# A change to a kernel

A Trainium2 kernel in raw Bass. Each change is traced through the code before it is run; then its result is given, and at the end why.

## The inputs

The reference program's inputs, by name, type and shape:

~~~text
L0_attn_x: float32 [8, 1024, 256]
L0_attn_W_dt: float32 [256, 256]
L0_attn_b_dt: float32 [256]
L0_attn_W_B: float32 [8, 256]
L0_attn_W_C: float32 [8, 256]
L0_attn_A_log: float32 [256, 8]
L0_attn_D_param: float32 [256]
L0_ffn_gate_w: float32 [15, 256]
L0_ffn_fc1_w: float32 [15, 512, 256]
L0_ffn_fc1_b: float32 [15, 512]
L0_ffn_geglu_mult: float32 [15, 256]
L0_ffn_fc2_w: float32 [15, 256, 256]
L0_ffn_fc2_b: float32 [15, 256]
L0_ffn_s_fc1_w: float32 [1024, 256]
L0_ffn_s_fc1_b: float32 [1024]
L0_ffn_s_geglu_mult: float32 [512]
L0_ffn_s_fc2_w: float32 [256, 512]
L0_ffn_s_fc2_b: float32 [256]
~~~

## The kernel

This version passes the check below. Parts that the changes do not touch are left out, as marked.

~~~python
from contextlib import ExitStack
import concourse.bass as bass
from concourse import mybir
F32 = mybir.dt.float32
I32 = mybir.dt.int32
U32 = mybir.dt.uint32
BF16 = mybir.dt.bfloat16
ALU = mybir.AluOpType
ACT = mybir.ActivationFunctionType
AX = mybir.AxisListType
ds = bass.ds
P = 128
# ... lines 13 to 19 left out
SEG = 10
TOPK = 3
SLOTS = 4
SLOTS_LOG = 2
class Memory:
    pass
def model_kernel(nc, x, W_dt_t, b_dt, W_bc_t, A_log, D_param, gate_t, fc1_t, fc1_b, mult_t, fc2_t,
                 fc2_b, s_fc1_t, s_fc1_b, s_mult, s_fc2_t, s_fc2_b, out):
    NB, T, D = x.shape
    N = A_log.shape[1]
    E, F = mult_t.shape[1], mult_t.shape[0]
    FS = s_mult.shape[0]
    TOK = NB * T
    TILES = TOK // P
    KD = D // P
    XT = TOK * TOPK // P + E
# ... lines 36 to 40 left out
    GT = 4
    GROUPS = TILES // GT
# ... lines 43 to 46 left out
    x_skip = nc.dram_tensor("x_skip", (TOK, D), F32, kind="Internal").ap()
# ... lines 48 to 54 stand in the diff
            return ctx.enter_context(nc.sbuf_tensor(name, shape, dt))
        phase_sems = []
        phase_no = [0]
        def sem(name):
# ... lines 59 to 64 stand in the diff
            if not isinstance(count, int) or count > 0:
                eng.wait_ge(signal, count)
# ... lines 67 to 87 left out
        def sems(name, n=2):
            return [sem(f"{name}{i}") for i in range(n)]
        bank = ctx.enter_context(nc.psum_tensor("bank", [P, 8, 512], F32))
        arena_x = sb("arena_x", [P, KD * TOK])
        arena_dt = sb("arena_dt", [P, KD * TOK])
        xT = arena_x[:, :].rearrange("p (k t) -> p k t", k=KD)
        dtT = arena_dt[:, :].rearrange("p (k t) -> p k t", k=KD)
        w1 = arena_dt[:, 0:KD * E * 2 * F].rearrange("p (k e f) -> p k (e f)", k=KD, e=E)
        w2 = arena_x[:, 0:KD * E * D].rearrange("p (k e f) -> p k (e f)", k=KD, e=E)
        b1 = arena_x[:, KD * E * D:KD * E * D + E * 2 * F]
        ident = sb("ident", [P, P])
        ones = sb("ones", [P, P])
        minus_half = sb("minus_half", [P, 1])
        half = sb("half", [P, 8])
        expert_no = sb("expert_no", [P, E])
        out_of_bounds = sb("out_of_bounds", [P, 1], I32)
        KS = FS // P
        GN = GT * P
# ... lines 106 to 108 left out
        def shared_expert(phase_sb, weights, g0, n, to, summed_up=None):
            sh = Memory()
            def sb(name, shape):
                return phase_sb(f"{name}_from{g0}", shape)
# ... lines 113 to 117 left out
            sglu = [sb(f"sglu{s}", [P, KS, GN]) for s in range(2)]
# ... lines 119 to 227 left out
        with ExitStack() as part:
            def sb(name, shape, dt=F32):
                return part.enter_context(nc.sbuf_tensor(name, shape, dt))
# ... lines 231 to 237 left out
            def sb(name, shape, dt=F32):
                return weights_part.enter_context(nc.sbuf_tensor(name, shape, dt))
# ... lines 240 to 245 left out
            def sb(name, shape, dt=F32):
                return load_part.enter_context(nc.sbuf_tensor(name, shape, dt))
            CH = GT * P
# ... lines 249 to 501 left out
            def sb(name, shape, dt=F32):
                return fast_part.enter_context(nc.sbuf_tensor(name, shape, dt))
# ... lines 504 to 765 left out
            with nc.If(rescaled > 0):
                nc.all_engine_barrier()
                scan_part = ExitStack()
                def sb(name, shape, dt=F32):
                    return scan_part.enter_context(nc.sbuf_tensor(name, shape, dt))
# ... lines 771 to 926 left out
                def sb(name, shape, dt=F32):
                    return turn_part.enter_context(nc.sbuf_tensor(name, shape, dt))
# ... lines 929 to 933 left out
                with nc.Block() as block:
                    @block.sync
                    def _(sp):
# ... lines 937 to 944 left out
                    def _(act):
# ... lines 946 to 950 left out
                    def _(pe):
# ... lines 952 to 959 left out
                    def _(dve):
                        def body(i):
# ... lines 962 to 964 left out
                            dve.tensor_tensor(x2[:], xs[:], bank[:, 0, 0:D], ALU.add).then_inc(x2_made, 1)
# ... lines 966 to 968 left out
        with ExitStack() as part:
# ... lines 970 to 978 stand in the diff
                              sb("sb2", [P, D]))
            sw1, sb1, sw2, sb2 = shared_weights
# ... lines 981 to 986 stand in the diff
                   for c in range(2)]
            left = KD * E * 2 * F
# ... lines 989 to 1000 left out
            best_f = [sb(f"best_f{c}", [P, GT, TOPK]) for c in range(2)]
# ... lines 1002 to 1004 left out
            CHOSEN = GT * TOPK * E
            def chosen_like(at):
                return arena_x[:, at:at + CHOSEN].rearrange("p (i k e) -> p i k e", i=GT, k=TOPK)
            chosen = [chosen_like(spare + c * CHOSEN) for c in range(2)]
            one_row = chosen_like(spare + 2 * CHOSEN)
# ... lines 1010 to 1012 left out
            taken = [arena_x[:, spare + c * GT * E:spare + (c + 1) * GT * E].rearrange("p (i e) -> p i e", i=GT)
# ... lines 1014 to 1044 stand in the diff
            st_made, ag_made, ep_made, mean_turned, rs_made, off_made, xn2_made, xn2_turned, xnT_made = [sem(n) for n in (
                "st_made", "ag_made", "ep_made", "mean_turned", "rs_made", "off_made", "xn2_made", "xn2_turned",
                "xnT_made")]
            logits_done, logitT_made, logits_turned, logits_kept, best_made, at_made, index_made = [sem(n) for n in (
                "logits_done", "logitT_made", "logits_turned", "logits_kept", "best_made", "at_made", "index_made")]
            chosen_made, taken_made, seen_made, ranked, rank_read, row_step, rows_made = [sem(n) for n in (
# ... lines 1051 to 1072 stand in the diff
                def _(sp):
# ... lines 1074 to 1088 left out
                    with nc.allow_non_contiguous_dma(reason="small constants, once"):
                        sp.dma_start(sb1[:], s_fc1_b.rearrange("(k p) -> p k", p=P)).then_inc(s_loaded, 16)
# ... lines 1091 to 1098 stand in the diff
                        for g in routed_at(q):
# ... lines 1100 to 1112 left out
                def _(pool):
                    def rstds(g):
# ... lines 1115 to 1117 left out
                        pool.tensor_scalar(rstd[c][:], meanvar[c][:, :, 1], EPS, None, ALU.add).then_inc(ep_made, 1)
# ... lines 1119 to 1121 left out
                        pool.tensor_tensor(rstd[c][:], rstd[c][:], minus_half[:].to_broadcast([P, GT]), ALU.pow)\
                            .then_inc(rs_made, 1)
# ... lines 1124 to 1166 stand in the diff
                        pe.wait_ge(xn2_made, g + 1)
# ... lines 1168 to 1180 left out
                    def turn_logits(g):
                        pe.wait_ge(logitT_made, g + 1)
                        for i in range(GT):
# ... lines 1184 to 1196 stand in the diff
                        pe.wait_ge(xnT_made, group_of[j] + 1)
# ... lines 1198 to 1207 left out
                    def fc2(j, p):
                        pe.wait_ge(glu_made, KS * (j + 1))
                        wait(pe, acc_made, 2 * j + p)
                        for i in range(2):
                            for k in range(KS):
                                last = pe.matmul(bank[:, 6, i * D:(i + 1) * D],
                                                 sglu[j % 2][:, k, (2 * p + i) * P:(2 * p + i + 1) * P], sw2[:, k, :],
                                                 start=(k == 0), stop=(k == KS - 1))
# ... lines 1216 to 1221 stand in the diff
                        for g in routed_at(q - 1):
                            logits(g)
# ... lines 1224 to 1230 stand in the diff
                            pe.wait_ge(s_scaled, 1)
                        if 0 <= q < SLOTS_ALL:
# ... lines 1233 to 1242 stand in the diff
                    w2_rows = fc2_t.rearrange("(k p) e d -> p k (e d)", p=P)
                    b1_row, b2_row = fc1_b.rearrange("e f -> (e f)"), fc2_b.rearrange("e d -> (e d)")
# ... lines 1245 to 1269 left out
                    def load_b1(m):
                        at = ds(m * B1P, B1P)
                        act.dma_start(b1[:, at], b1_row[at].partition_broadcast(P)).then_inc(w_loaded, 16)
                    act.preload_act_table_set("gelu_and_others")
                    for q in range(FIRST, LAST):
# ... lines 1275 to 1283 left out
                        for g in routed_at(q + 1):
                            normalise(g)
# ... lines 1286 to 1293 stand in the diff
                            for s in range(2):
# ... lines 1295 to 1298 left out
                        if q == turn_slot(GROUPS - 1) + 5:
                            act.wait_ge(logits_turned, GROUPS)
                            act.wait_ge(ranked, GROUPS)
                            act.wait_ge(rows_made, GROUPS)
                            load_b1(3)
                    act.preload_act_table_set("exp_and_others")
# ... lines 1305 to 1310 stand in the diff
                    def measure(g):
# ... lines 1312 to 1319 left out
                    def three_best(g):
                        dve.wait_ge(logits_turned, g + 1)
                        here = slice(g * GT, (g + 1) * GT)
# ... lines 1323 to 1332 left out
                    def choose(g):
                        s, here = g % 2, slice(g * GT, (g + 1) * GT)
                        dve.wait_ge(at_made, g + 1)
# ... lines 1336 to 1342 stand in the diff
                        dve.wait_ge(chosen_made, g + 1)
# ... lines 1344 to 1347 left out
                        for i in range(GT):
                            wait(dve, seen_made, GT * g + i)
# ... lines 1350 to 1373 stand in the diff
                        s = j % 2
# ... lines 1375 to 1377 left out
                    def add_out(j, p):
                        dve.wait_ge(bias_in, j + 1)
                        dve.wait_ge(o_done, 2 * j + p + 1)
                        dve.tensor_tensor(xm[j % 2][:, 2 * p:2 * p + 2, :], xm[j % 2][:, 2 * p:2 * p + 2, :],
                                          bank[:, 6, :].rearrange("p (i d) -> p i d", i=2), ALU.add).then_inc(acc_made, 1)
                    def scale_w2(m):
                        k, e0, e1 = m // 2, (0, EH)[m % 2], (EH, E)[m % 2]
                        rows_k = w2[:, k, :].rearrange("p (e d) -> p e d", e=E)[:, e0:e1, :]
                        dve.tensor_tensor(rows_k, rows_k, wmul[:, k, e0:e1].unsqueeze(2).to_broadcast([P, e1 - e0, D]),
                                          ALU.mult).then_inc(w_scaled, 1)
                    n = [0]
                    def table(ins):
                        ins.then_inc(table_step, 1)
# ... lines 1391 to 1398 stand in the diff
                        table(dve.tensor_tensor_scan(tiles_to[:], ones[:, 0:E], n_tiles[:], 0.0, ALU.mult, ALU.add))
# ... lines 1400 to 1415 stand in the diff
                        if q == 0:
# ... lines 1417 to 1419 left out
                        for g in routed_at(q - 2):
# ... lines 1421 to 1426 stand in the diff
                            dve.wait_ge(logits_kept, GROUPS)
                            dve.wait_ge(index_made, GROUPS)
                            dve.tensor_tensor(ek[:], all_best[:], all_best[:, :, 0:1].to_broadcast([P, TILES, TOPK]),
                                              ALU.subtract).then_inc(shift_made, 1)
                            dve.tensor_tensor(here, here, all_best[:, :, 0:1].to_broadcast([P, TILES, E]), ALU.subtract)\
                               .then_inc(shift_made, 1)
                        if 0 <= q < SLOTS_ALL:
                            glu(q)
# ... lines 1435 to 1440 stand in the diff
                            if g + 3 < GROUPS:
# ... lines 1442 to 1450 stand in the diff
                    table(dve.tensor_tensor(ek[:], ek[:], z_sum[:].unsqueeze(2).to_broadcast([P, TILES, TOPK]), ALU.mult))
                    table(dve.tensor_reduce(s_sum[:], ek[:], AX.X, ALU.add))
# ... lines 1453 to 1467 stand in the diff
            act_g = [sb(f"act_g{s}", [P, F]) for s in range(2)]
            glu = [sb(f"glu{s}", [P, F]) for s in range(2)]
            gluT = [sb(f"gluT{s}", [P, F // P, P]) for s in range(2)]
# ... lines 1471 to 1480 stand in the diff
                                          "glu_turned", "gluT_made", "ye_done", "ye_made")]
# ... lines 1482 to 1501 stand in the diff
                        pool.wait_ge(ye_made, j + 1)
# ... lines 1503 to 1509 stand in the diff
                        gather(j)
                    for j in range(XT):
# ... lines 1512 to 1516 left out
                    for c in range(NB4):
                        pool.wait_ge(ye_stored[c], 16 * (XT // NB4))
                @block.tensor
                def _(pe):
                    for s in range(2):
# ... lines 1522 to 1532 stand in the diff
# ... lines 1533 to 1561 left out
# ... lines 1562 to 1567 stand in the diff
                    for j in range(XT):
# ... lines 1569 to 1579 left out
                def _(act):
# ... lines 1581 to 1607 left out
                def _(dve):
                    dve.wait_ge(owners_turned, 1)
                    dve.tensor_scalar(exp_f[:].rearrange("o (q s) -> o s q", s=2), bank[0:1, 2:4, 0:XT // 2], float(E - 1), None,
# ... lines 1611 to 1624 stand in the diff
                        e_no = dve.value_load(tile_expert[0:1, ds(j, 1)], min_val=0, max_val=E - 1)
                        dve.wait_ge(h_done, j + 1)
                        wait(dve, glu_made, j - 1)
                        dve.tensor_tensor(hid[s][:], bank[:, 2 + s, :], b1[:, ds(e_no * (2 * F), 2 * F)],
                                          ALU.add).then_inc(hid_made, 1)
                    def gate_glu(c, j):
# ... lines 1631 to 1634 left out
                        dve.tensor_tensor(glu[s][:], hid[s][:, 0:F], act_g[s][:], ALU.mult).then_inc(glu_made, 1)
                    def take_y(c, it, j):
# ... lines 1637 to 1639 left out
# ... lines 1640 to 1645 stand in the diff
                        if not isinstance(j, int) or j + 1 < XT:
# ... lines 1647 to 1655 left out
            def sb(name, shape, dt=F32):
                return part.enter_context(nc.sbuf_tensor(name, shape, dt))
# ... lines 1658 to 1670 left out
            def place(g):
                return order.index(g)
# ... lines 1673 to 1675 left out
            with nc.Block() as block:
                @block.sync
                def _(sp):
# ... lines 1679 to 1796 left out
    shape = a["L0_attn_x"].shape
# ... lines 1798 to 1801 left out
~~~

## The check

Each version is built for the chip and then run in the instruction-level simulator with its race detector on. The run must end, and the outputs must be finite and agree with the reference within bounds. A version can fail by a data race, a semaphore race, a deadlock, NaN or inf, wrong values, a read of memory that it has not written, or a refusal by the build. The simulator fills memory that was never written with NaN and refuses most reads of bytes that still belong to an earlier tile.

## Change 1, to the kernel above

~~~diff
--- before.py
+++ after.py
@@ -48,7 +48,6 @@
     x_mid = nc.dram_tensor("x_mid", (TOK, D), F32, kind="Internal").ap()
     x_norm = nc.dram_tensor("x_norm", (TOK, D), F32, kind="Internal").ap()
     bc_rows = nc.dram_tensor("bc_rows", (2 * N, TOK), F32, kind="Internal").ap()
-    row_table = nc.dram_tensor("row_table", ((E + 1) * TILES * P, 1), F32, kind="Internal").ap()
     choice_out = nc.dram_tensor("choice_out", (TOK * SLOTS + XT * P, D), F32, kind="Internal").ap()
     with ExitStack() as ctx:
         def sb(name, shape, dt=F32):
@@ -59,6 +58,7 @@
             phase_sems.append(nc.alloc_semaphore(f"{name}_of{phase_no[0]}"))
             return phase_sems[-1]
         passed = ctx.enter_context(nc.semaphore("passed"))
+        late_loaded = ctx.enter_context(nc.semaphore("late_loaded"))
         def settle(eng):
             eng.sem_inc(passed, 1)
         def wait(eng, signal, count):
@@ -970,9 +970,8 @@
             def sb(name, shape, dt=F32):
                 return part.enter_context(nc.sbuf_tensor(name, shape, dt))
             weight = sb("weight", [P, TILES, TOPK])
-            row_i = sb("row_i", [P, TILES, TOPK], I32)
+            ids = sb("ids", [P, XT], I32)
             tile_expert = sb("tile_expert", [1, XT], I32)
-            tile_row = sb("tile_row", [P, 2], I32)
             owner = sb("owner", [P, 2])
             b2 = sb("b2", [P, E * D])
             shared_weights = (sb("sw1", [P, KD, 2 * FS]), sb("sb1", [P, 2 * KS]), sb("sw2", [P, KS, D]),
@@ -981,6 +980,8 @@
             route_part = ExitStack()
             def sb(name, shape, dt=F32):
                 return route_part.enter_context(nc.sbuf_tensor(name, shape, dt))
+            W1N, W2N = 8, 4
+            W1P, W2P, B1P = E * 2 * F // W1N, E * D // W2N, E * 2 * F // 4
             late, GD = KD * E * D, GT * D
             x2 = [arena_x[:, late + c * GD:late + (c + 1) * GD].rearrange("p (i d) -> p i d", i=GT) for c in range(4)]
             xn2 = [arena_x[:, late + (4 + c) * GD:late + (5 + c) * GD].rearrange("p (i d) -> p i d", i=GT)
@@ -1014,31 +1015,56 @@
                      for c in range(2)]
             assert spare + 2 * GT * E <= late + E * 2 * F
             seen = [sb(f"seen{c}", [P, GT, E]) for c in range(2)]
-            row_f = sb("row_f", [P, GT, E])
             picked = sb("picked", [P, GT, TOPK])
             ek = weight
             z_sum = sb("z_sum", [P, TILES])
             s_sum = z_sum
-            first_row = sb("first_row", [P, E])
-            ints = sb("ints", [P, TILES * TOPK], I32)
-            choice_i = ints[:].rearrange("p (i k) -> p i k", k=TOPK)
-            choice_all = sb("choice_all", [P, TILES, TOPK])
+            ints = sb("ints", [P, XT], I32)
+            choice_all = sb("choice_all", [P, TILES * TOPK])
             step_f = sb("step_f", [P, TILES])
             two_f = sb("two_f", [P, 2])
             counted = sb("counted", [P, E])
             n_tiles = sb("n_tiles", [P, E])
             tiles_to = sb("tiles_to", [P, E])
             past = sb("past", [P, 2, E])
-            skipped = sb("skipped", [P, 2, E])
-            tiles_ahead = sb("tiles_ahead", [P, 2])
-            tile_row_f = sb("tile_row_f", [P, 2])
             xm = [sb(f"xm{c}", [P, GT, D]) for c in range(2)]
             sgel = sb("sgel", [P, GN])
             sglu = [sb(f"sglu{c}", [P, KS, GN]) for c in range(2)]
             smul = sb("smul", [P, KS])
             wmul = sb("wmul", [P, KD, E])
-            RPP = (E + 1) * TILES // P
-            junk = sglu[1][:].rearrange("p k t -> p (k t)")[:, 0:RPP * P]
+            GK, RING_COLS = GT * TOPK, 8
+            HK, COLS = GK // 2, E * RING_COLS
+            row_i = sb("row_i", [P, GK], I32)
+            slot_block_i = sb("slot_block_i", [P, 2, GK], I32)
+            slot_block = [sb(f"slot_block{c}", [P, 2, GK]) for c in range(2)]
+            column = [sb(f"column{c}", [P, GK]) for c in range(2)]
+            room = [0]
+            def in_b2(shape, parts=P, dt=F32):
+                at, words = room[0], 1
+                for size in shape:
+                    words *= size
+                room[0] += words
+                assert room[0] <= E * D
+                return b2[0:parts, at:at + words]
+            slot_hot = [in_b2([HK, P]).rearrange("p (m c) -> p m c", m=HK) for _ in range(2)]
+            column_hot = [in_b2([HK, COLS]).rearrange("p (m c) -> p m c", m=HK) for _ in range(2)]
+            HOTS = room[0] // XT
+            tile_hot = [b2[0:COLS, (g % HOTS) * XT:(g % HOTS + 1) * XT] for g in range(GROUPS)]
+            empty, ids_f = b2[:, 0:XT], b2[:, XT:2 * XT]
+            number = in_b2([XT])
+            late_out = [in_b2([P], COLS) for _ in range(2)]
+            same_expert, lower_expert = in_b2([COLS], E), in_b2([COLS], E)
+            counts_at = in_b2([GROUPS + 1], E)
+            blocks_at = in_b2([GROUPS + 1], E)
+            first_block = in_b2([GROUPS + 1], COLS)
+            ahead_f = in_b2([GROUPS], COLS)
+            tile_of = in_b2([GROUPS], COLS)
+            ring_no = in_b2([1], COLS)
+            last_w1 = (W1N - 1) * W1P
+            ids_placed = [arena_dt[0:COLS, last_w1 + g * P:last_w1 + (g + 1) * P] for g in range(7)]
+            ids_placed += [arena_dt[0:COLS, E * 2 * F + last_w1 + g * P:E * 2 * F + last_w1 + (g + 1) * P] for g in range(7)]
+            ids_placed += late_out
+            assert len(ids_placed) == GROUPS and 7 * P <= W1P
             x2_loaded, xn2_stored, xm_loaded, stored = sems("x2_loaded", 4), sems("xn2_stored"), sems("xm_loaded"), sems("sh_stored")
             gate_loaded, s_loaded, w2_loaded, w_loaded, s_scaled, w_scaled = [sem(n) for n in (
                 "gate_loaded", "s_loaded", "w2_loaded", "w_loaded", "s_scaled", "w_scaled")]
@@ -1051,22 +1077,22 @@
                 "chosen_made", "taken_made", "seen_made", "ranked", "rank_read", "row_step", "rows_made")]
             gate_done, x_done, gelu_made, glu_made, o_done, bias_in, acc_made = [sem(n) for n in (
                 "gate_done", "x_done", "gelu_made", "glu_made", "o_done", "bias_in", "acc_made")]
-            consts_made, earlier_made, pads_made, junk_made, cleared = [sem(n) for n in (
-                "consts_made", "earlier_made", "pads_made", "junk_made", "cleared")]
-            counts_done, table_step, shift_made, exp_made = [sem(n) for n in (
-                "counts_done", "table_step", "shift_made", "exp_made")]
-            c_sent = sems("c_sent", 4)
+            consts_made, earlier_made, pads_made = [sem(n) for n in ("consts_made", "earlier_made", "pads_made")]
+            table_step, shift_made, exp_made = [sem(n) for n in ("table_step", "shift_made", "exp_made")]
+            hots_made, hots_read, out_kept = [sem(n) for n in (
+                "hots_made", "hots_read", "out_kept")]
+            blocks_made, blocks_spread, tiles_hot, tile_hot_read, ids_kept = [sem(n) for n in (
+                "blocks_made", "blocks_spread", "tiles_hot", "tile_hot_read", "ids_kept")]
             SLOTS_ALL = G1 * KS
-            FIRST, LAST = -4, SLOTS_ALL + 2
+            FIRST, LAST = -4, SLOTS_ALL + 3
             def turn_slot(g):
                 return 5 * g // 2 - 3
             def routed_at(q):
                 return [g for g in range(GROUPS) if turn_slot(g) == q]
             def last_shared_upto(g):
                 return max([j for j in range(G1) if group_of[j] <= g], default=-1)
-            W1N, W2N = 8, 4
-            W1P, W2P, B1P = E * 2 * F // W1N, E * D // W2N, E * 2 * F // 4
-            W_LOADS = W1N + W2N + 4
+            W_LOADS = W1N - 1 + 4
+            CONSTS = 14
             EH = (E + 1) // 2
             with nc.Block() as block:
                 @block.sync
@@ -1091,8 +1117,6 @@
                         sp.dma_start(smul[:], s_mult.rearrange("(k p) -> p k", p=P)).then_inc(s_loaded, 16)
                     sp.dma_start(sw2[:], s_fc2_t.rearrange("(k p) f -> p k f", p=P)).then_inc(s_loaded, 16)
                     sp.dma_start(sb2[:], s_fc2_b.partition_broadcast(P)).then_inc(s_loaded, 16)
-                    sp.wait_ge(junk_made, 1)
-                    sp.dma_start(row_table.rearrange("(p r) o -> p (r o)", p=P), junk).then_inc(cleared, 16)
                     load_xm(0)
                     load_xm(1)
                     for q in range(FIRST, LAST):
@@ -1124,43 +1148,38 @@
                         pool.wait_ge(mean_turned, g + 1)
                         pool.wait_ge(rs_made, g + 1)
                         pool.tensor_tensor(off[c][:], minus_mean[c % 2][:], rstd[c][:], ALU.mult).then_inc(off_made, 1)
-                    def scatter(g):
-                        pool.wait_ge(rows_made, g + 1)
-                        for t in range(g * GT, (g + 1) * GT):
-                            wait(pool, c_sent[t % 4], 48 * (t // 4))
-                            for k in range(TOPK):
-                                pool.indirect_dma_start(
-                                    out=row_table, out_offset=bass.IndirectOffsetOnAxis(ap=row_i[:, t, k:k + 1], axis=0),
-                                    in_=choice_all[:, t, k:k + 1], in_offset=None).then_inc(c_sent[t % 4], 16)
                     rstds(0)
                     pool.memset(earlier, 1.0).then_inc(earlier_made, 1)
-                    pool.memset(junk, float(1 << 20)).then_inc(junk_made, 1)
                     pool.wait_ge(earlier_made, 1)
                     pool.affine_select(out=earlier, in_=earlier, compare_op=ALU.is_gt, fill=0.0,
                                        base=0, pattern=[[1, P]], channel_multiplier=-1).then_inc(earlier_made, 1)
                     rstds(1)
-                    pool.iota(ints[:].rearrange("p (g i k) -> p g i k", i=GT, k=TOPK),
-                              pattern=[[SLOTS * GT * P, GROUPS], [SLOTS, GT], [1, TOPK]], base=0,
-                              channel_multiplier=SLOTS * GT).then_inc(consts_made, 1)
-                    pool.wait_ge(consts_made, 1)
-                    pool.tensor_copy(choice_all[:], choice_i).then_inc(consts_made, 1)
-                    pool.wait_ge(consts_made, 2)
-                    pool.iota(ints[:, 0:TILES], pattern=[[P, TILES]], base=0, channel_multiplier=0).then_inc(consts_made, 1)
-                    pool.wait_ge(consts_made, 3)
-                    pool.tensor_copy(step_f[:], ints[:, 0:TILES]).then_inc(consts_made, 1)
-                    pool.wait_ge(consts_made, 4)
-                    pool.iota(ints[:, 0:2], pattern=[[1, 2]], base=0, channel_multiplier=2).then_inc(consts_made, 1)
-                    pool.wait_ge(consts_made, 5)
-                    pool.tensor_copy(two_f[:], ints[:, 0:2]).then_inc(consts_made, 1)
+                    made = [0]
+                    def const(ins):
+                        ins.then_inc(consts_made, 1)
+                        made[0] += 1
+                        pool.wait_ge(consts_made, made[0])
+                    const(pool.iota(ints[:, 0:TILES * TOPK].rearrange("p (g i k) -> p g i k", i=GT, k=TOPK),
+                                    pattern=[[SLOTS * GT * P, GROUPS], [SLOTS, GT], [1, TOPK]], base=1,
+                                    channel_multiplier=SLOTS * GT))
+                    const(pool.tensor_copy(choice_all[:], ints[:, 0:TILES * TOPK]))
+                    const(pool.iota(ints[:], pattern=[[1, XT]], base=0, channel_multiplier=0))
+                    const(pool.tensor_copy(number, ints[:]))
+                    const(pool.iota(ints[:, 0:TILES], pattern=[[P, TILES]], base=0, channel_multiplier=0))
+                    const(pool.tensor_copy(step_f[:], ints[:, 0:TILES]))
                     rstds(2)
-                    pool.wait_ge(consts_made, 6)
-                    pool.wait_ge(cleared, 16)
+                    const(pool.iota(ints[:, 0:2], pattern=[[1, 2]], base=0, channel_multiplier=2))
+                    const(pool.tensor_copy(two_f[:], ints[:, 0:2]))
+                    const(pool.iota(ints[0:E, 0:COLS], pattern=[[1, E], [0, RING_COLS]], base=0, channel_multiplier=-1))
+                    const(pool.tensor_copy(same_expert, ints[0:E, 0:COLS]))
+                    const(pool.tensor_scalar(lower_expert, same_expert, 0.0, None, ALU.is_gt))
+                    const(pool.tensor_scalar(same_expert, same_expert, 0.0, None, ALU.is_equal))
+                    const(pool.iota(ints[0:COLS, 0:1], pattern=[[0, 1]], base=TILES, channel_multiplier=1))
+                    const(pool.tensor_copy(ring_no, ints[0:COLS, 0:1]))
+                    assert made[0] == CONSTS
                     for g in range(GROUPS):
                         if g + 3 < GROUPS:
                             rstds(g + 3)
-                        scatter(g)
-                    for c in range(4):
-                        pool.wait_ge(c_sent[c], 48 * (TILES // 4))
                 @block.tensor
                 def _(pe):
                     def turn(g):
@@ -1184,13 +1203,27 @@
                             last = pe.transpose(bank[:, 3, i * (E + 1):i * (E + 1) + E], logitT[:, i * P:(i + 1) * P],
                                                 ident[0:E, 0:E])
                         last.then_inc(logits_turned, 1)
-                    def rank(g):
+                    def rank(g, n_placed):
                         pe.wait_ge(seen_made, GT * (g + 1))
                         wait(pe, rank_read, g)
+                        wait(pe, out_kept, n_placed)
+                        pe.matmul(bank[0:E, 7, 64 + g:65 + g], seen[g % 2][:, 0, :], ones[:, 0:1], start=True, stop=True)
+                        if g == GROUPS - 1:
+                            pe.matmul(bank[0:E, 7, 65 + g:66 + g], seen[0][:, 0, :], ones[:, 0:1], start=True, stop=True)
+                            pe.matmul(bank[:, 7, 96:96 + E], ones[:], seen[0][:, 0, :], start=True, stop=True)
                         pe.matmul(bank[:, 7, 0:GT * E], earlier, taken[g % 2].rearrange("p i e -> p (i e)"),
                                   start=True, stop=False)
                         pe.matmul(bank[:, 7, 0:GT * E], ones[:], seen[g % 2][:].rearrange("p i e -> p (i e)"),
                                   start=False, stop=True).then_inc(ranked, 1)
+                    def place(g, n_ranked):
+                        wait(pe, rank_read, n_ranked)
+                        wait(pe, out_kept, g)
+                        for h in range(2):
+                            pe.wait_ge(hots_made, 2 * g + h + 1)
+                            for m in range(HK):
+                                last = pe.matmul(bank[0:COLS, 7, P:2 * P], column_hot[h][:, m, :], slot_hot[h][:, m, :],
+                                                 start=(h == 0 and m == 0), stop=(h == 1 and m == HK - 1))
+                            last.then_inc(hots_read, 1)
                     def fc1(q):
                         j, i = q // KS, q % KS
                         xT_j = xnT[group_of[j] % 4]
@@ -1216,6 +1249,7 @@
                         last.then_inc(o_done, 1)
                     pe.wait_ge(gate_loaded, 16)
                     pe.wait_ge(earlier_made, 2)
+                    n_ranked, n_placed = 0, 0
                     for q in range(FIRST, LAST):
                         for g in routed_at(q):
                             turn(g)
@@ -1224,7 +1258,11 @@
                         for g in routed_at(q - 2):
                             turn_logits(g)
                         for g in routed_at(q - 4):
-                            rank(g)
+                            rank(g, n_placed)
+                            n_ranked += 1
+                        for g in routed_at(q - 8):
+                            place(g, n_ranked)
+                            n_placed += 1
                         j, i = q // KS, q % KS
                         if q == 0:
                             pe.wait_ge(s_loaded, 80)
@@ -1233,10 +1271,15 @@
                             fc1(q)
                         if j >= 1 and i < 2:
                             fc2(j - 1, i)
-                        if turn_slot(GROUPS - 1) + 5 == q:
-                            pe.wait_ge(rank_read, GROUPS)
-                            pe.matmul(bank[:, 7, 64:64 + E], ones[:], seen[0][:, 0, :], start=True, stop=True)\
-                              .then_inc(counts_done, 1)
+                    pe.wait_ge(blocks_made, 1)
+                    pe.matmul(bank[0:COLS, 3, 0:GROUPS], same_expert, blocks_at[:, 0:GROUPS], start=True, stop=True)
+                    pe.matmul(bank[0:COLS, 3, GROUPS:GROUPS + 1], lower_expert, blocks_at[:, GROUPS:GROUPS + 1], start=True,
+                              stop=True).then_inc(blocks_spread, 1)
+                    pe.wait_ge(out_kept, GROUPS)
+                    for g in range(GROUPS):
+                        pe.wait_ge(tiles_hot, g + 1)
+                        pe.matmul(bank[:, 5, 0:XT], ids_placed[g], tile_hot[g], start=(g == 0), stop=(g == GROUPS - 1))\
+                          .then_inc(tile_hot_read, 1)
                 @block.scalar
                 def _(act):
                     w1_rows = fc1_t.rearrange("(k p) e f -> p k (e f)", p=P)
@@ -1286,8 +1329,7 @@
                         if q % 2 == 1 and 0 < q < 2 * W2N:
                             at = ds(q // 2 * W2P, W2P)
                             act.dma_start(w2[:, :, at], w2_rows[:, :, at]).then_inc(w2_loaded, 16)
-                            act.dma_start(b2[:, at], b2_row[at].partition_broadcast(P)).then_inc(w_loaded, 16)
-                        if q % 2 == 1 and 2 * W2N < q < 2 * W2N + 2 * W1N:
+                        if q % 2 == 1 and 2 * W2N < q < 2 * W2N + 2 * (W1N - 1):
                             at = ds((q // 2 - W2N) * W1P, W1P)
                             act.dma_start(w1[:, :, at], w1_rows[:, :, at]).then_inc(w_loaded, 16)
                         if q == turn_slot(GROUPS - 1) + 2:
@@ -1305,6 +1347,11 @@
                     act.wait_ge(shift_made, 2)
                     act.activation(all_logits[:, :, 0:E], all_logits[:, :, 0:E], ACT.Exp).then_inc(exp_made, 1)
                     act.activation(ek[:], ek[:], ACT.Exp).then_inc(exp_made, 1)
+                    act.wait_ge(tile_hot_read, GROUPS)
+                    at = ds(last_w1, W1P)
+                    act.dma_start(w1[:, :, at], w1_rows[:, :, at]).then_inc(late_loaded, 16)
+                    act.wait_ge(ids_kept, 1)
+                    act.dma_start(b2[:], b2_row.partition_broadcast(P)).then_inc(late_loaded, 16)
                     act.wait_ge(w_loaded, 16 * W_LOADS)
                 @block.vector
                 def _(dve):
@@ -1336,7 +1383,7 @@
                         dve.tensor_copy(all_best[:, here, :], best[s][:, :, 0:TOPK])
                         dve.tensor_copy(best_f[s][:], best_at[s][:, :, 0:TOPK]).then_inc(index_made, 1)
                         dve.wait_ge(index_made, g + 1)
-                        wait(dve, row_step, 2 * (g - 1))
+                        wait(dve, row_step, 5 * (g - 1))
                         dve.tensor_tensor(
                             chosen[s], expert_no[:].unsqueeze(1).unsqueeze(2).to_broadcast([P, GT, TOPK, E]),
                             best_f[s][:].unsqueeze(3).to_broadcast([P, GT, TOPK, E]), ALU.is_equal).then_inc(chosen_made, 1)
@@ -1350,24 +1397,48 @@
                             onto = seen[s][:, i + 1, :] if i + 1 < GT else seen[1 - s][:, 0, :]
                             dve.tensor_tensor(onto, seen[s][:, i, :], taken[s][:, i, :], ALU.add).then_inc(seen_made, 1)
                     def rows(g):
-                        s, here = g % 2, slice(g * GT, (g + 1) * GT)
+                        s = g % 2
                         dve.wait_ge(ranked, g + 1)
-                        dve.tensor_tensor(row_f[:], bank[:, 7, 0:GT * E].rearrange("p (i e) -> p i e", e=E),
-                                          first_row[:].unsqueeze(1).to_broadcast([P, GT, E]), ALU.add).then_inc(rank_read, 1)
-                        dve.wait_ge(rank_read, g + 1)
-                        dve.tensor_tensor(one_row, chosen[s], row_f[:].unsqueeze(2).to_broadcast([P, GT, TOPK, E]),
-                                          ALU.mult).then_inc(row_step, 1)
-                        dve.wait_ge(row_step, 2 * g + 1)
+                        dve.tensor_tensor(one_row, chosen[s],
+                                          bank[:, 7, 0:GT * E].rearrange("p (i e) -> p i e", e=E).unsqueeze(2)
+                                          .to_broadcast([P, GT, TOPK, E]), ALU.mult).then_inc(row_step, 1)
+                        if g == GROUPS - 1:
+                            dve.tensor_copy(counted[:], bank[:, 7, 96:96 + E])
+                            dve.tensor_scalar(counts_at[:, GROUPS:GROUPS + 1], bank[0:E, 7, 65 + g:66 + g], float(P - 1), None,
+                                              ALU.add)
+                        dve.tensor_copy(counts_at[:, g:g + 1], bank[0:E, 7, 64 + g:65 + g]).then_inc(rank_read, 1)
+                        dve.wait_ge(row_step, 5 * g + 1)
                         dve.tensor_reduce(picked[:], one_row, AX.X, ALU.add).then_inc(row_step, 1)
-                        dve.wait_ge(row_step, 2 * g + 2)
-                        dve.tensor_copy(row_i[:, here, :], picked[:]).then_inc(rows_made, 1)
+                        dve.wait_ge(row_step, 5 * g + 2)
+                        dve.tensor_copy(row_i[:], picked[:].rearrange("p i k -> p (i k)")).then_inc(row_step, 1)
+                        dve.wait_ge(row_step, 5 * g + 3)
+                        dve.tensor_scalar(slot_block_i[:, 0, :], row_i[:], P - 1, None, ALU.bitwise_and)
+                        dve.tensor_scalar(slot_block_i[:, 1, :], row_i[:], 7, RING_COLS - 1, ALU.logical_shift_right,
+                                          ALU.bitwise_and).then_inc(row_step, 1)
+                        dve.wait_ge(row_step, 5 * g + 4)
+                        dve.tensor_copy(slot_block[s][:], slot_block_i[:]).then_inc(row_step, 1)
+                        dve.wait_ge(row_step, 5 * g + 5)
+                        dve.scalar_tensor_tensor(column[s][:], best_f[s][:].rearrange("p i k -> p (i k)"), float(RING_COLS),
+                                                 slot_block[s][:, 1, :], ALU.mult, ALU.add).then_inc(rows_made, 1)
+                    def hots(g, h):
+                        dve.wait_ge(rows_made, g + 1)
+                        wait(dve, hots_read, 2 * g + h - 1)
+                        for m in range(HK):
+                            at = h * HK + m
+                            dve.tensor_scalar(slot_hot[h][:, m, :], number[:, 0:P], slot_block[g % 2][:, 0, at:at + 1],
+                                              choice_all[:, g * GK + at:g * GK + at + 1], ALU.is_equal, ALU.mult)
+                        dve.tensor_tensor(
+                            column_hot[h], number[:, 0:COLS].unsqueeze(1).to_broadcast([P, HK, COLS]),
+                            column[g % 2][:, h * HK:(h + 1) * HK].unsqueeze(2).to_broadcast([P, HK, COLS]), ALU.is_equal)\
+                            .then_inc(hots_made, 1)
+                    def keep_out(g):
+                        dve.wait_ge(hots_read, 2 * g + 2)
+                        dve.tensor_copy(ids_placed[g], bank[0:COLS, 7, P:2 * P]).then_inc(out_kept, 1)
                     def glu(q):
                         j, i = q // KS, q % KS
                         dve.wait_ge(x_done, q + 1)
                         dve.wait_ge(gelu_made, q + 1)
                         wait(dve, o_done, 2 * (j - 1))
-                        if q == KS:
-                            dve.wait_ge(cleared, 16)
                         dve.scalar_tensor_tensor(sglu[j % 2][:, i, :], bank[:, 1, :], sb1[:, i:i + 1], sgel[:],
                                                  ALU.add, ALU.mult).then_inc(glu_made, 1)
                     def add_bias(j):
@@ -1391,8 +1462,6 @@
                         n[0] += 1
                         dve.wait_ge(table_step, n[0])
                     def tile_table():
-                        dve.wait_ge(counts_done, 1)
-                        table(dve.tensor_copy(counted[:], bank[:, 7, 64:64 + E]))
                         table(dve.tensor_tensor(over, counted[:].unsqueeze(2).to_broadcast([P, E, TILES]),
                                                 step_f[:].unsqueeze(1).to_broadcast([P, E, TILES]), ALU.is_gt))
                         table(dve.tensor_reduce(n_tiles[:], over, AX.X, ALU.add))
@@ -1400,16 +1469,36 @@
                         table(dve.tensor_tensor(past[:], two_f[:].unsqueeze(2).to_broadcast([P, 2, E]),
                                                 tiles_to[:].unsqueeze(1).to_broadcast([P, 2, E]), ALU.is_ge))
                         table(dve.tensor_reduce(owner[:], past[:], AX.X, ALU.add))
-                        table(dve.tensor_tensor(skipped[:], past[:], n_tiles[:].unsqueeze(1).to_broadcast([P, 2, E]), ALU.mult))
-                        table(dve.tensor_reduce(tiles_ahead[:], skipped[:], AX.X, ALU.add))
-                        table(dve.scalar_tensor_tensor(tile_row_f[:], owner[:], float(TILES), two_f[:], ALU.mult, ALU.add))
-                        table(dve.tensor_tensor(tile_row_f[:], tile_row_f[:], tiles_ahead[:], ALU.subtract))
-                        table(dve.tensor_copy(tile_row[:], tile_row_f[:]))
+                    def blocks():
+                        counts_i = ints[0:E, 0:GROUPS + 1]
+                        table(dve.tensor_copy(counts_i, counts_at))
+                        table(dve.tensor_scalar(counts_i, counts_i, 7, None, ALU.logical_shift_right))
+                        dve.tensor_copy(blocks_at, counts_i).then_inc(blocks_made, 1)
+                    def tiles_of_blocks():
+                        ahead_i = ints[0:COLS, 0:GROUPS]
+                        dve.wait_ge(blocks_spread, 1)
+                        table(dve.tensor_copy(first_block, bank[0:COLS, 3, 0:GROUPS + 1]))
+                        table(dve.tensor_scalar(ahead_f, first_block[:, 0:GROUPS], -1.0, ring_no, ALU.mult, ALU.add))
+                        table(dve.tensor_copy(ahead_i, ahead_f))
+                        table(dve.tensor_scalar(ahead_i, ahead_i, RING_COLS - 1, None, ALU.bitwise_and))
+                        table(dve.tensor_copy(ahead_f, ahead_i))
+                        table(dve.scalar_tensor_tensor(tile_of, ahead_f, first_block[:, GROUPS:GROUPS + 1],
+                                                       first_block[:, 0:GROUPS], ALU.add, ALU.add))
+                        dve.wait_ge(hots_read, 2 * GROUPS)
+                        for g in range(GROUPS):
+                            wait(dve, tile_hot_read, g - HOTS + 1)
+                            dve.tensor_scalar(tile_hot[g], number[0:COLS, :], tile_of[:, g:g + 1], None, ALU.is_equal)\
+                               .then_inc(tiles_hot, 1)
+                    def read_ids():
+                        dve.wait_ge(tile_hot_read, GROUPS)
+                        table(dve.tensor_scalar(empty, bank[:, 5, 0:XT], 0.0, float(1 << 20), ALU.is_equal, ALU.mult))
+                        table(dve.scalar_tensor_tensor(ids_f, bank[:, 5, 0:XT], -1.0, empty, ALU.add, ALU.add))
+                        dve.tensor_copy(ids[:], ids_f).then_inc(ids_kept, 1)
                     measure(0)
                     dve.memset(all_logits, -3.0e38).then_inc(pads_made, 1)
                     dve.memset(seen[0][:, 0, :], 0.0).then_inc(pads_made, 1)
-                    dve.tensor_scalar(first_row[:], expert_no[:], float(TILES * P), None, ALU.mult).then_inc(pads_made, 1)
-                    dve.wait_ge(pads_made, 3)
+                    dve.wait_ge(pads_made, 2)
+                    dve.wait_ge(consts_made, 4)
                     measure(1)
                     measure(2)
                     for q in range(FIRST, LAST):
@@ -1421,6 +1510,8 @@
                             three_best(g)
                         for g in routed_at(q - 4):
                             rows(g)
+                        for g in routed_at(q - 8):
+                            keep_out(g)
                         j, i = q // KS, q % KS
                         if q == SLOTS_ALL:
                             here = all_logits[:, :, 0:E]
@@ -1435,6 +1526,8 @@
                         if j >= 1 and i < 2:
                             add_out(j - 1, i)
                         if q == SLOTS_ALL:
+                            dve.wait_ge(consts_made, CONSTS)
+                            blocks()
                             tile_table()
                         for g in routed_at(q - 2):
                             choose(g)
@@ -1442,9 +1535,13 @@
                                 measure(g + 3)
                         if i == 3 and 0 <= j < G1:
                             add_bias(j)
+                        for h in range(2):
+                            for g in routed_at(q - 6 - h):
+                                hots(g, h)
                         if q in (22, 25, 28, 31):
                             dve.wait_ge(w2_loaded, 16 * (1 + W2N))
                             scale_w2((q - 22) // 3)
+                    tiles_of_blocks()
                     dve.wait_ge(exp_made, 2)
                     table(dve.tensor_reduce(z_sum[:], all_logits[:, :, 0:E], AX.X, ALU.add))
                     table(dve.reciprocal(z_sum[:], z_sum[:]))
@@ -1453,15 +1550,14 @@
                     table(dve.tensor_scalar(s_sum[:], s_sum[:], 1e-20, None, ALU.add))
                     table(dve.reciprocal(s_sum[:], s_sum[:]))
                     table(dve.tensor_tensor(weight[:], ek[:], s_sum[:].unsqueeze(2).to_broadcast([P, TILES, TOPK]), ALU.mult))
+                    read_ids()
             route_part.close()
             end_phase()
             exp_part = ExitStack()
             def sb(name, shape, dt=F32):
                 return exp_part.enter_context(nc.sbuf_tensor(name, shape, dt))
             NB4 = 8
-            row_ids = sb("row_ids", [XT // 2, 2, P])
-            ids = sb("ids", [P, 2, XT // 2], I32)
-            tokens = sb("tokens", [P, 2, XT // 2], I32)
+            tokens = sb("tokens", [P, XT], I32)
             xg = [sb(f"xg{c}", [P, D]) for c in range(NB4)]
             xgT = [sb(f"xgT{s}", [P, KD, P]) for s in range(2)]
             hid = [sb(f"hid{s}", [P, 2 * F]) for s in range(2)]
@@ -1471,10 +1567,10 @@
             ye = [sb(f"ye{c}", [P, D]) for c in range(NB4)]
             exp_f = sb("exp_f", [1, XT])
             owners_turned = sem("owners_turned")
-            spare_ids = sb("spare_ids", [P, 2, XT // 2], I32)
+            spare_ids = sb("spare_ids", [P, XT], I32)
             spare_made = sem("spare_made")
             expert_step = sem("expert_step")
-            ids_loaded, ids_turned, ids_made = sem("ids_loaded"), sem("ids_turned"), sem("ids_made")
+            ids_made = sem("ids_made")
             xg_loaded, ye_stored = sems("xg_loaded", NB4), sems("ye_stored", NB4)
             (xg_turned, xgT_made, h_done, hid_made, gelu_made, glu_made, glu_turned, gluT_made, y_done,
              ye_made) = [sem(n) for n in ("xg_turned", "xgT_made", "h_done", "hid_made", "gelu_made", "glu_made",
@@ -1482,20 +1578,16 @@
             with nc.Block() as block:
                 @block.gpsimd
                 def _(pool):
-                    for s in range(2):
-                        pool.indirect_dma_start(
-                            out=row_ids[:, s, :], out_offset=None, in_=row_table.rearrange("(r p) o -> r (p o)", p=P),
-                            in_offset=bass.IndirectOffsetOnAxis(ap=tile_row[0:XT // 2, s:s + 1], axis=0)).then_inc(ids_loaded, 16)
-                    pool.iota(spare_ids[:], pattern=[[P, 2], [2 * P, XT // 2]], base=SLOTS * TOK, channel_multiplier=1)\
+                    pool.iota(spare_ids[:], pattern=[[P, XT]], base=SLOTS * TOK, channel_multiplier=1)\
                         .then_inc(spare_made, 1)
-                    pool.wait_ge(ids_made, 4)
+                    pool.wait_ge(ids_made, 3)
                     def gather(j):
                         c = j % NB4
                         wait(pool, xg_turned, j - NB4 + 1)
                         wait(pool, xg_loaded[c], 16 * (j // NB4))
                         pool.indirect_dma_start(
                             out=xg[c][:], out_offset=None, in_=x_norm,
-                            in_offset=bass.IndirectOffsetOnAxis(ap=tokens[:, j % 2, j // 2:j // 2 + 1], axis=0))\
+                            in_offset=bass.IndirectOffsetOnAxis(ap=tokens[:, j:j + 1], axis=0))\
                             .then_inc(xg_loaded[c], 16)
                     def scatter(j):
                         c = j % NB4
@@ -1503,7 +1595,7 @@
                         wait(pool, ye_stored[c], 16 * (j // NB4))
                         pool.indirect_dma_start(
                             out=choice_out,
-                            out_offset=bass.IndirectOffsetOnAxis(ap=ids[:, j % 2, j // 2:j // 2 + 1], axis=0),
+                            out_offset=bass.IndirectOffsetOnAxis(ap=ids[:, j:j + 1], axis=0),
                             in_=ye[c][:], in_offset=None).then_inc(ye_stored[c], 16)
                     AHEAD = NB4 - 2
                     for j in range(AHEAD):
@@ -1522,11 +1614,6 @@
                         last = pe.matmul(bank[0:1, 2 + s, 0:XT // 2], owner[0:XT // 2, s:s + 1],
                                          ident[0:XT // 2, 0:XT // 2], start=True, stop=True)
                     last.then_inc(owners_turned, 1)
-                    pe.wait_ge(ids_loaded, 32)
-                    for s in range(2):
-                        last = pe.transpose(bank[:, s, 0:XT // 2], row_ids[:, s, :], ident[0:XT // 2, 0:XT // 2])
-                    last.then_inc(ids_turned, 1)
-                    pe.wait_ge(ids_made, 1)
                     def turn_x(c, it, j):
                         s = c % 2
                         pe.wait_ge(xg_loaded[c % NB4], 16 * (it + 1))
@@ -1562,6 +1649,7 @@
                     turn_x(0, 0, 0)
                     turn_x(1, 0, 1)
                     pe.wait_ge(expert_step, 2)
+                    pe.wait_ge(late_loaded, 32)
                     e_of = {0: expert_of(0)}
                     fc1(0, 0, e_of[0])
                     e_of[1] = expert_of(1)
@@ -1611,14 +1699,11 @@
                                       ALU.min).then_inc(expert_step, 1)
                     dve.wait_ge(expert_step, 1)
                     dve.tensor_copy(tile_expert[:], exp_f[:]).then_inc(expert_step, 1)
-                    dve.wait_ge(ids_turned, 1)
-                    dve.tensor_copy(ids[:], bank[:, 0:2, 0:XT // 2]).then_inc(ids_made, 1)
-                    dve.wait_ge(ids_made, 1)
                     dve.wait_ge(spare_made, 1)
                     dve.tensor_tensor(ids[:], ids[:], spare_ids[:], ALU.min).then_inc(ids_made, 1)
+                    dve.wait_ge(ids_made, 1)
+                    dve.tensor_scalar(tokens[:], ids[:], SLOTS_LOG, None, ALU.logical_shift_right).then_inc(ids_made, 1)
                     dve.wait_ge(ids_made, 2)
-                    dve.tensor_scalar(tokens[:], ids[:], SLOTS_LOG, None, ALU.logical_shift_right).then_inc(ids_made, 1)
-                    dve.wait_ge(ids_made, 3)
                     dve.tensor_scalar(tokens[:], tokens[:], TOK - 1, None, ALU.min).then_inc(ids_made, 1)
                     def add_bias(c, j):
                         s = c % 2
@@ -1640,6 +1725,7 @@
                         dve.tensor_tensor(ye[c % NB4][:], bank[:, 6 + c % 2, 0:D], b2[:, ds(e_no * D, D)], ALU.add)\
                            .then_inc(ye_made, 1)
                     dve.wait_ge(expert_step, 2)
+                    dve.wait_ge(late_loaded, 32)
                     add_bias(0, 0)
                     gate_glu(0, 0)
                     def step(it, c, j):
~~~

### Trace

1. The diff, hunk by hunk.
 - DRAM `row_table` is removed; `late_loaded` is added outside the phase semaphores.
 - `ids` [P, XT] replaces `tile_row` and the old `row_i`.
 - The `W1N`/`W1P` constants move up.
 - Route buffers: `row_i`, `slot_block_i`, `slot_block`, `column`, many views cut from `b2` by `in_b2`, and `ids_placed` in `arena_dt` plus two in `b2`.
 - Semaphores: `hots_made`, `hots_read`, `out_kept`, `blocks_made`, `blocks_spread`, `tiles_hot`, `tile_hot_read`, `ids_kept` are added; `LAST` grows by 1.
 - sp drops the junk store. Pool drops its scatters and gets 14 `const` steps.
 - pe: `rank` gains count matmuls in bank 7, `place` is new, and a tail uses banks 3 and 5.
 - act: the last w1 piece and `b2` load late.
 - dve: `rows` is rewritten; `hots`, `keep_out`, `blocks`, `tiles_of_blocks`, `read_ids` are new; the prologue gains a wait on `consts_made`.
 - Expert phase: `ids` is used directly, `ids_made` counts to 3, and waits on `late_loaded` are added.

2. Sizes. `ids_placed` has 7 + 7 + 2 = 16 entries, so `GROUPS` is 16, `TILES` 64 and `TOK` 8192. `bank[:, 6, i * D:(i + 1) * D]` with two pieces allows D = 256, so KD = 2. `hid` of 2F columns is read from a 512-column bank, so F = 256. Does `in_b2` fit? With E = 15, COLS = 120 and XT = 208. The hot tiles take 1536 + 1440 = 2976 words, `number` 208, `late_out` 256, the two expert masks 240, and the small tables 17·3 + 16·2 + 1 = 84. The sum is 3764, within E·D = 3840. HOTS = 2976 // 208 = 14. 7·128 = 896 is at most W1P = 960. The builder's assertions hold with E = 15.

3. SBUF space. The old `row_i`, `row_f`, `first_row`, `skipped` and the tile-row tables leave; `ids` and a few hundred bytes arrive. There is no growth worth a sum.

4. Bank 7 layout. `rank` uses columns 0:60, column 64+g up to 80, and 96:111; `place` uses 128:256. `start=True` clears bits over the whole bank, which the Trainium skill's PSUM page states. Can that break an open group? Each group's matmuls run contiguously on pe: `place` waits inside its own group but issues nothing foreign there, and `rank` closes with `stop=True`. pe writing while dve reads bank 7 is excluded: `rank` waits for `rank_read` and `out_kept, n_placed`, and `place` waits for `rank_read, n_ranked` and `out_kept, g`. Closed.

5. The `hots`/`place` cycle. Turn slots are -3, -1, 2, 4, 7, ..., 34. For g = 1, `hots(1, 0)` runs at q = 5 and waits for `hots_read` 1, given by `place(0)` at pe's q = 5. That needs `hots_made` 2, made by dve at q = 4. For g = 0, `keep_out(0)` at q = 5 waits for `hots_read` 2, from the same `place(0)`. In the middle, g = 7 has slot 14: `hots` at 20 and 21, `place` at 22. For g = 15, slot 34 gives `place` and `keep_out` at q = 42. `LAST` = SLOTS_ALL + 3 reaches that if SLOTS_ALL is at least 40; the exact value stands in left-out lines. No cycle appears here.

6. `rows`. `row_step` rises five times: product, `picked`, `row_i`, `slot_block_i`, `slot_block`. The waits 5g+1 to 5g+5 match, and so does `wait(dve, row_step, 5 * (g - 1))` in `choose`. `slot_block[s]` written by `rows(g)` was last read by `hots(g - 2, 1)`; between the two, `keep_out(g - 2)` on dve waits for `hots_read` 2(g - 2) + 2, which `place(g - 2)` gives only after its wait for the `hots_made` of `hots(g - 2, 1)`. The integer operations act on I32 tiles. Closed.

7. The table tail. `ring_no` is 64 + p, so `(64 + p - first_block) & 7` is non-negative before the mask. `same_expert` selects the expert of a column; `lower_expert` sums the tiles of lower experts. `tile_hot[14]` waits for `tile_hot_read` 1 before reusing region 0. `b2` loads only after `ids_kept`, and the last w1 piece after `tile_hot_read` 16. Both loads are awaited through `late_loaded` 32 before pe's and dve's first expert use. Closed. Whether some other tenant sits under `ids_placed` early in this phase is in left-out lines.

8. The constants on Pool. Which values must exist before dve uses them? `hots` reads `number` (made by the 4th `const`) and `choice_all` (2nd). The new line `dve.wait_ge(consts_made, 4)` orders that. `const` increments once each: six up to `step_f`, two for `two_f`, four for the expert masks, two for `ring_no`, giving 14 = `CONSTS`. The counts agree.

9. Where does that wait stand against Pool's order? The dve queue runs: `measure(0)`; the two memsets; `dve.wait_ge(pads_made, 2)`; `dve.wait_ge(consts_made, 4)`; then `measure(1)`; `measure(2)`. The Pool queue runs: `rstds(0)`; `pool.memset(earlier, 1.0)`; `affine_select`; `rstds(1)`; and only then the first `const(pool.iota(...))`. `consts_made` is therefore 0 until Pool has got past `rstds(1)`.

10. Does `rstds(1)` need `measure(1)`? It computes `pool.tensor_scalar(rstd[c][:], meanvar[c][:, :, 1], EPS, None, ALU.add)`: group 1's variance plus EPS. Variances come from dve's `measure`, paired with `rstds` group for group: both are run for 0, 1, 2 at the start and for g + 3 in the loops. The semaphores `st_made` and `ag_made` exist for those statistics. The line holding Pool's wait (1115 to 1117) is left out, but `rstds(1)` cannot read group 1's variance correctly without waiting for `measure(1)` to write it. In the passing version this closed, because dve waited there only on `pads_made`, raised by dve itself, and went straight to `measure(1)`.

11. By hand. dve finishes `measure(0)`, reaches `pads_made` 2, and stops at `consts_made >= 4` with the value 0. Pool finishes `rstds(0)` and the two `earlier` steps (`earlier_made` 2), enters `rstds(1)`, and stops for group 1's statistics. Those come from `measure(1)`, which stands behind dve's stopped wait. No other queue raises `consts_made`: all its increments are in Pool's `const`. None but dve makes `measure(1)`'s result. Both queues wait for ever.

12. Could a different issue order rescue it? In raw Bass each engine's stream is as written, and the Trainium skill's PSUM page gives the VectorE and GpSimd queues as strict FIFO. `measure(1)` does not pass a wait in front of it. pe, act and sp soon stall too: `turn` needs `xn2_made` for group 1, which needs its rstd.

13. Weighing. The routing arithmetic, PSUM groups and late loads traced clean where printed. The fault is certain on every schedule and is met in the phase prologue, before any new buffer is read: dve at `dve.wait_ge(consts_made, 4)` against Pool at `rstds(1)`. The only gap is the unprinted wait inside `rstds`; were it absent, the passing code would race on `meanvar`. The forecast is a deadlock.

Verdict before the run: it deadlocks (chance of passing: 4 in 100).

### Result

The version deadlocked.

~~~text
DeadlockException: Deadlock detected!
simulate(): machine quiescent with 13 timeline(s) still parked — deadlock:
  Core 0: PL waits for DVE, DVE waits for PL.
  The program has branches, so an instruction said to be still to come may never run.
  Core 0: PL is stuck at I-7619 (TensorScalarPtr, kernel.py:1142): ag_made_of4 (Sem119) is 1 and must be >= 2. DVE I-9353 (BNStatsAggregate, kernel.py:1365) would add 1, but comes 8 instructions after I-9344, where DVE is stuck; 14 more instructions would add to it.
  Core 0: DVE is stuck at I-9344 (EventSemaphore, just before kernel.py:1361): consts_made_of4 (Sem148) is 0 and must be >= 4. PL I-7626 (Iota, kernel.py:1162) would add
~~~

## Trying a fix

Step 11 of the trace found this cycle. The message's `consts_made` 0 of 4 is DVE's wait in front of `measure(1)`; its `ag_made` 1 of 2 is Pool's in `rstds(1)`, ahead of every `const`. The wait belongs in `hots`, the first reader of `number` and `choice_all`.

~~~diff
--- before.py
+++ after.py
@@ -1422,4 +1422,5 @@
                                                  slot_block[s][:, 1, :], ALU.mult, ALU.add).then_inc(rows_made, 1)
                     def hots(g, h):
+                        dve.wait_ge(consts_made, 4)
                         dve.wait_ge(rows_made, g + 1)
                         wait(dve, hots_read, 2 * g + h - 1)
@@ -1499,5 +1500,4 @@
                     dve.memset(seen[0][:, 0, :], 0.0).then_inc(pads_made, 1)
                     dve.wait_ge(pads_made, 2)
-                    dve.wait_ge(consts_made, 4)
                     measure(1)
                     measure(2)
~~~

DVE now issues `measure(1)` and `measure(2)` unhindered, so Pool can pass `rstds(1)` and make the four constants long before `hots(0, 0)` at q = 3. The repeated wait takes nothing from the count, and Pool's later increments are ordered after the four counted. The new risk is small. What weighs more is that nothing after the prologue has run yet: a left-out tenant of `arena_dt` or bank 5, or `LAST`, could still hold a second fault. Chance of passing: 77 in 100.

The patched version passed the check.

The run confirms that `consts_made` closed the circle and that no second fault stood behind it in this check; the patched version was not run on a chip. The patch cures the fault and gives up no part of the change. The wait runs on each of the 32 `hots` calls, and after the first it holds nothing back. By the printed order it would likely also serve after `measure(2)`.

## Why change 1 failed

The deciding rule comes from the code and the message: each engine passes its waits in written order, so an increment behind a wait comes only once that wait is met. Before the change, the prologue wait on dve was for `pads_made`, which dve raises itself.

A chip would hang too: the code makes the waits circular, and the Trainium skill's page on debugging hangs names an unsatisfiable set of semaphore waits as a usual cause.

The trace in hindsight. The forecast was right, for the real cause. Steps 9 to 11 decided it by setting the two prologues side by side. Step 10 rested on left-out lines for Pool's wait inside `rstds`; the message settles the gap named in step 13. One slip in step 5: for `hots_read` 1, "That needs `hots_made` 2, made by dve at q = 4". `place` waits for 2·0 + 0 + 1 = 1 before its first increment, made at q = 3; the value 2 is needed for `hots_read` 2. The conclusion there stands. Whether SLOTS_ALL meets step 5's bound, and whether step 7's question of another tenant under `ids_placed` has a clean answer, stay on unprinted lines, though the patched version passed.

To carry over. When a wait is added to an engine's queue, find the last increment it needs on the other engine and check whether anything at or ahead of that increment waits, directly or through a third engine, for work behind the new wait. Put the wait just before the first read it protects, if that breaks the circle.
